# A change to a kernel

A Trainium2 kernel in Tile. Each change is traced through the code before it is run; then its result is given, and at the end why.

## The inputs

From the reference program:

~~~python
kernel_name = 'mk_seq_preln_d1_jaxref_r4_9ed6d1'
_drawn_inputs = setup_inputs
def setup_inputs(seed: int=0):
    np.random.seed(seed)
    _w = jnp.asarray
    def _L0_attn_setup():
        import jax, jax.numpy as jnp
        import numpy as np
        DIM = 256
        HEADS = 16
        DIM_HEAD = 64
        DIM_INNER = HEADS * DIM_HEAD
        def rms_norm(x, gamma):
            eps = 1e-12
            norm = jnp.maximum(jnp.linalg.norm(x, axis=-1, keepdims=True), eps)
            return x / norm * x.shape[-1] ** 0.5 * (gamma + 1.0)
        key = jax.random.key(seed)
        k1, k2, k3 = jax.random.split(key, 3)
        x = jax.random.normal(k1, (2, 512, DIM), dtype=jnp.float32)
        gamma = jnp.zeros((DIM,), dtype=jnp.float32)
        w_qkv = jax.random.normal(k2, (DIM, DIM_INNER * 3), dtype=jnp.float32) * DIM ** (-0.5)
        w_out = jax.random.normal(k3, (DIM_INNER, DIM), dtype=jnp.float32) * DIM_INNER ** (-0.5)
        return {'x': x, 'gamma': gamma, 'w_qkv': w_qkv, 'w_out': w_out}
    _L0_attn_in = _L0_attn_setup()
    def _L0_ffn_setup():
        import jax, jax.numpy as jnp
        import numpy as np
        NUM_EXPERTS = 8
        TOP_K = 2
        key = jax.random.key(seed)
        ks = jax.random.split(key, 4)
        B, S, H, F = (4, 1024, 256, 1024)
        x = jax.random.normal(ks[0], (B, S, H), dtype=jnp.float32)
        router_w = jax.random.normal(ks[1], (H, NUM_EXPERTS), dtype=jnp.float32) * 0.02
        w1 = jax.random.normal(ks[2], (H, F), dtype=jnp.float32) * 0.02
        b1 = jnp.zeros((F,), dtype=jnp.float32)
        w2 = jax.random.normal(ks[3], (F, H), dtype=jnp.float32) * 0.02
        b2 = jnp.zeros((H,), dtype=jnp.float32)
        return {'x': x, 'router_w': router_w, 'w1': w1, 'b1': b1, 'w2': w2, 'b2': b2}
    _L0_ffn_in = _L0_ffn_setup()
    _d = {'L0_attn_x': _L0_attn_in['x'], 'L0_attn_gamma': _L0_attn_in['gamma'], 'L0_attn_w_qkv': _L0_attn_in['w_qkv'], 'L0_attn_w_out': _L0_attn_in['w_out'], 'L0_ffn_router_w': _L0_ffn_in['router_w'], 'L0_ffn_w1': _L0_ffn_in['w1'], 'L0_ffn_b1': _L0_ffn_in['b1'], 'L0_ffn_w2': _L0_ffn_in['w2'], 'L0_ffn_b2': _L0_ffn_in['b2']}
    _x0 = _d['L0_attn_x']
    _d['L0_attn_x'] = jax.random.normal(jax.random.fold_in(jax.random.key(seed), 1), (8, 512, 256), dtype=_x0.dtype)
    del _x0
    return _d
def setup_inputs(seed=0):
    import zlib
    import numpy as np
    out = dict(_drawn_inputs(seed))
    spreads = {'L0_attn_gamma': (0.0, 0.416), 'L0_ffn_b1': (0.0, 0.1), 'L0_ffn_b2': (0.0, 0.1)}
    factors = {'L0_ffn_router_w': 8.0}
    for name, (base, spread) in spreads.items():
        noise = np.random.default_rng([zlib.crc32(name.encode()), seed]).standard_normal(out[name].shape)
        drawn = base * np.exp(spread * noise) if base else spread * noise
        out[name] = jnp.asarray(drawn.astype(out[name].dtype))
    for name, factor in factors.items():
        out[name] = (out[name] * factor).astype(out[name].dtype)
    return out
~~~

## The kernel

This version passes the check below. Parts that the changes do not touch are left out, as marked.

~~~python
from contextlib import ExitStack
from math import log
import concourse.bass as bass
import concourse.tile as tile
from concourse import mybir
from concourse.bass import ts
from concourse.masks import make_identity
from concourse._compat import with_exitstack
F32 = mybir.dt.float32
F32R = mybir.dt.float32r
F16 = mybir.dt.float16
U32 = mybir.dt.uint32
AF = mybir.ActivationFunctionType
ALU = mybir.AluOpType
AX = mybir.AxisListType
PSUM = bass.MemoryType.PSUM
DRAM = bass.MemoryType.DRAM
HEADS = 16
DH = 64
LN_EPS = 1e-5
NORM_EPS = 1e-12
P = 128
KEEP = False
PIN = 127
FREE = 1
RING = 4
SHIFT = 10
VW = 130
class Ordered:
    def __init__(self, tc, engine, on=False):
        self.tc, self.engine, self.on, self.last = tc, engine, on, None
    def __getattr__(self, name):
        method = getattr(self.engine, name)
        def issue(*args, **kw):
            i = method(*args, **kw)
            if self.on:
                if self.last is not None:
                    self.tc.add_manual_dep(
                        i.ins, self.last.name,
                        mybir.DependencyInfo(
                            mybir.DependencyClass.NoSync, mybir.DependencyReason.DATA
# ... lines 42 to 48 left out
    def __init__(self, tc):
        nc = tc.nc
        self.tensor = Ordered(tc, nc.tensor, True)
        self.vector, self.scalar = Ordered(tc, nc.vector), Ordered(tc, nc.scalar)
        self.gpsimd, self.sync = Ordered(tc, nc.gpsimd), Ordered(tc, nc.sync)
    def keep_order(self, on):
        for e in (self.vector, self.scalar, self.gpsimd, self.sync):
            e.on = on
# ... lines 57 to 70 left out
):
    nc = Core(tc)
    nc.keep_order(True)
    B, S, D = x.shape
    INNER = HEADS * DH
    NE = router_w.shape[1]
    NF = w1.shape[1] // P
    NT = S // P
    NC = D // P
    NP = HEADS // 2
    NTA = B * NT
    const = ctx.enter_context(tc.tile_pool(name="const", bufs=1))
    stat = ctx.enter_context(tc.tile_pool(name="stat", bufs=1))
    tiny = ctx.enter_context(tc.tile_pool(name="tiny", bufs=3))
    stage = ctx.enter_context(tc.tile_pool(name="stage", bufs=6))
    dram = ctx.enter_context(tc.tile_pool(name="dram", bufs=1, space=DRAM))
# ... lines 87 to 89 left out
    def load_x(b, queues=(nc.sync,)):
        xs[b] = const.tile([P, NT, D], F32, tag="x", name=f"x{b}", bufs=2)
        for i, q in enumerate(queues):
            rows = ts(i, NT // len(queues))
            q.dma_start(out=xs[b][:, rows, :], in_=xr[b][:, rows, :])
    def staged(name, src, eng, shape=(NC, 512)):
        t = stage.tile([P, *shape], F32, tag="stage", name=name)
        eng.dma_start(out=t, in_=src)
        return t
    wqkv_r = w_qkv.rearrange("(c p) f -> p c f", p=P)
    load_x(0, (nc.sync, nc.scalar))
    gam = const.tile([P, NC], F32, name="gam")
    nc.sync.dma_start(out=gam, in_=gamma.rearrange("(c p) -> p c", p=P))
    raw = {}
    for name, off, eng in (
        ("q0", 0, nc.scalar), ("k0", INNER, nc.sync), ("v0", 2 * INNER, nc.sync),
        ("v1", 2 * INNER + 512, nc.sync), ("q1", 512, nc.sync), ("k1", INNER + 512, nc.sync),
    ):
        raw[name] = staged(f"w_{name}", wqkv_r[:, :, off : off + 512], eng)
    load_x(1)
    w_r = const.tile([P, NC, NE], F32, name="w_r")
    nc.sync.dma_start(out=w_r, in_=router_w.rearrange("(c p) e -> p c e", p=P))
    b_1 = const.tile([P, NF], F32, name="b_1")
    nc.sync.dma_start(out=b_1, in_=b1.rearrange("(c p) -> p c", p=P))
    b_2 = const.tile([P, D], F32, name="b_2")
    nc.sync.dma_start(out=b_2, in_=b2.partition_broadcast(P))
    ident = const.tile([P, P], F32, name="ident")
    make_identity(tc.nc, ident)
    halves = const.tile([P, 2, NT], F32, name="halves")
    nc.vector.memset(halves[:, 0, :], -0.5)
    nc.vector.memset(halves[:, 1, :], 0.5)
    ones = const.tile([P, P], F32R, name="ones")
    nc.vector.memset(ones.bitcast(F32), 1.0)
    gam1 = const.tile([P, NC], F32, name="gam1")
    first = const.tile([P, 1], F32, name="first")
    nc.scalar.activation(first, ones[:, 0:1].bitcast(F32), AF.Exp)
    wqk = [const.tile([P, NC, HEADS, P], F32R, tag=f"big{i}", name=f"wqk{i}") for i in range(2)]
    wr = const.tile([P, NC, 2 * NE], F32R, name="wr")
    def split(hi, lo, src, eng):
        nc.scalar.copy(hi, src)
        eng.tensor_tensor(lo, src, hi.bitcast(F32), ALU.subtract)
    def part_qk(n, half, c):
        hs, cs = slice(half * 8, half * 8 + 8), ts("qk".index(n), DH)
        src = raw[f"{n}{half}"].rearrange("p c (h e) -> p c h e", e=DH)[:, c]
        return wqk[0][:, c, hs, cs], wqk[1][:, c, hs, cs], src
    x2d = [dram.tile([P, NT, D], F32, tag=f"x2_{b}", name=f"x2_{b}") for b in range(B)]
    yTd = [dram.tile([P, NC, 2, S], F32, tag=f"yT_{b}", name=f"yT_{b}") for b in range(B)]
    comb = stat.tile([P, B, NT], F32, name="comb")
    with ExitStack() as att:
        work = att.enter_context(tc.tile_pool(name="work", bufs=1))
        e_p = att.enter_context(tc.tile_pool(name="e", bufs=4))
        hl_p = att.enter_context(tc.tile_pool(name="hl", bufs=2))
        o_p = att.enter_context(tc.tile_pool(name="o", bufs=2))
        ps_a = att.enter_context(tc.tile_pool(name="ps_a", bufs=2, space=PSUM))
        ps_s = att.enter_context(tc.tile_pool(name="ps_s", bufs=2, space=PSUM))
        ps_o = att.enter_context(tc.tile_pool(name="ps_o", bufs=1, space=PSUM))
        ps_m = att.enter_context(tc.tile_pool(name="ps_m", bufs=3, space=PSUM))
        def ring(name):
            return [work.tile([P, S], F32R, tag=f"{name}{r}", name=f"{name}{r}") for r in range(RING)]
        KK, QQ, K1, QL = ring("KK"), ring("QQ"), ring("K1"), ring("QL")
        VT = [work.tile([P, HEADS, VW], F16, tag=f"VT{r}", name=f"VT{r}") for r in range(2 * NT)]
        wv = [work.tile([P, NC, INNER], F32R, tag=f"wv{i}", name=f"wv{i}") for i in range(2)]
        wo = [work.tile([P, NP, D], F32R, tag=f"wo{i}", name=f"wo{i}") for i in range(2)]
        MX = [work.tile([P, 32], F32, tag=f"MX{r}", name=f"MX{r}") for r in range(3)]
        xnT, O, OT, po, hl = {}, {}, {}, {}, {}
        def bank(name):
            return ps_m.tile([P, S], F32, tag="pm", name=name)
        scales, wsq = {}, {}
        def square_wv(c, j):
            if j not in wsq:
                wsq[j] = stage.tile([P, NC, 512], F32R, tag="stage", name=f"wsq{j}")
            nc.scalar.activation(
                wsq[j][:, c, :], raw[f"v{j}"][:, c, :], AF.Square, scale=gam1[:, c : c + 1]
            )
        def sum_wv():
            pn = bank("pn")
            for j in range(NP):
                for c in range(NC):
                    nc.tensor.matmul(
                        pn[:, 2 * j : 2 * j + 2], wsq[j // 4][:, c, ts(j % 4, P)], ones[:, 0:2],
                        start=(c == 0 and j == 0), stop=(c == NC - 1), skip_group_check=True,
                    )
            return pn[:, 0 : 2 * NP].rearrange("p (j two) -> p j two", two=2)[:, :, 0]
        def find_scales(pn):
            v = nc.vector
            n2 = stat.tile([P, NP], F32, name="n2")
            v.tensor_scalar(n2, pn, 1e-30, 1e36, ALU.max, ALU.min)
            u = stat.tile([P, NP], U32, name="u")
            v.tensor_scalar(u, n2.bitcast(U32), 23, None, ALU.logical_shift_right)
            v.tensor_scalar(u, u, 3, None, ALU.add)
            v.tensor_scalar(u, u, 1, None, ALU.logical_shift_right)
            s = stat.tile([P, NP], U32, name="s")
            v.tensor_scalar(s, u, -1, 202, ALU.mult, ALU.add)
            si = stat.tile([P, NP], U32, name="si")
            v.tensor_scalar(si, u, 52, None, ALU.add)
            v.tensor_scalar(s, s, 23, None, ALU.logical_shift_left)
            v.tensor_scalar(si, si, 23, None, ALU.logical_shift_left)
            scales["v"], scales["o"] = s.bitcast(F32), si.bitcast(F32)
        def spread_scales(j, eng):
            dg = stage.tile([P, 4, P], F32R, tag="stage", name=f"dg{j}")
            ps = bank(f"ps{j}")
            for i in range(4):
                k = 4 * j + i
                eng.tensor_scalar(dg[:, i, :], ident, scales["v"][:, k : k + 1], None, ALU.mult)
            for i in range(4):
                nc.tensor.matmul(ps[:, ts(i, P)], ones, dg[:, i, :], start=True, stop=True)
            return ps
        def scale_wv(c, j, ps):
            rv = raw[f"v{j}"][:, c, :]
            nc.vector.tensor_tensor(rv, rv, ps, ALU.mult)
        def split_wv(c, j, eng):
            cols = ts(j, 512)
            split(wv[0][:, c, cols], wv[1][:, c, cols], raw[f"v{j}"][:, c, :], eng)
        raw_o = {}
        def load_wo(j):
            wo_r = w_out.rearrange("(c p) d -> p c d", p=P)
            raw_o[j] = staged(f"w_o{j}", wo_r[:, ts(j, 4), :], nc.sync, (4, D))
        def split_wo(k):
            t = raw_o[k // 4][:, k % 4, :]
            nc.vector.tensor_scalar(t, t, scales["o"][:, k : k + 1], None, ALU.mult)
            split(wo[0][:, k, :], wo[1][:, k, :], t, nc.vector)
        def split_wr():
            hi, lo = wr[:, :, 0:NE], wr[:, :, NE : 2 * NE]
            split(hi, lo, w_r, nc.vector)
        norm1, norm2 = {}, {}
        def new_norm(norm, b, tag):
            norm[b] = [tiny.tile([P, NT], F32, tag=f"{n}{tag}", name=n) for n in ("nm", "ssq")]
        def square(nm, ssq, xt, t):
            sq = e_p.tile([P, D], F32, tag="e", name="sq")
            c = slice(t, t + 1)
            nc.scalar.activation(sq, xt[:, t, :], AF.Square, bias=nm[:, c], accum_out=ssq[:, c])
        def sums1(b, ts_):
            if b not in norm1:
                new_norm(norm1, b, 1)
            nm = norm1[b][0][:, ts_]
            nc.vector.tensor_reduce(nm, xs[b][:, ts_, :], AX.X, ALU.add)
            nc.vector.tensor_scalar_mul(nm, nm, -1.0 / D)
        def scale1(b):
            ssq = norm1[b][1]
            t = tiny.tile([P, 2, NT], F32, tag="pow1", name="pow1")
            nc.vector.tensor_scalar(t[:, 0, :], ssq, 1.0 / D, LN_EPS, ALU.mult, ALU.add)
            nc.vector.tensor_scalar_max(t[:, 1, :], ssq, 1e-30)
            nc.gpsimd.tensor_tensor(t, t, halves, ALU.pow)
            norm1[b] += [t[:, 1, :], t[:, 0, :]]
        def scale1_length(b):
            norm, rstd = norm1[b][2:]
            nc.vector.tensor_mul(norm, norm, rstd)
        def scale1_floor(b):
            nc.vector.tensor_scalar_max(norm1[b][2], norm1[b][2], NORM_EPS)
        def scale1_invert(b):
            nc.vector.reciprocal(norm1[b][2], norm1[b][2])
        def scale1_product(b):
            norm, rstd = norm1[b][2:]
            nc.vector.scalar_tensor_tensor(norm, rstd, float(D) ** 0.5, norm, ALU.mult, ALU.mult)
        SCALE1 = (scale1, scale1_length, scale1_floor, scale1_invert, scale1_product)
        xn = {}
        def normalize(norm, b, t, tag):
            if t == 0:
                xn[tag, b] = work.tile([P, NT, D], F32, tag="xn", name=f"{tag}{b}")
            nm, _, sc = norm[b][:3]
            c = slice(t, t + 1)
            nc.vector.tensor_scalar(
                xn[tag, b][:, t, :], xs[b][:, t, :], nm[:, c], sc[:, c], ALU.add, ALU.mult
            )
        def transpose_x(b, c):
            if c == 0:
                xnT[b] = work.tile([P, NC, 2, S], F32R, tag="xnT", name=f"xnT{b}")
            pt = bank("pt")
            for t in range(NT):
                nc.tensor.transpose(pt[:, ts(t, P)], xn["x", b][:, t, ts(c, P)], ident)
            g = gam1[:, c : c + 1]
            hi, lo = xnT[b][:, c, 0, :], xnT[b][:, c, 1, :]
            return (
                lambda: nc.scalar.activation(hi, pt, AF.Copy, scale=g),
                lambda: nc.vector.scalar_tensor_tensor(
                    lo, pt, g, hi.bitcast(F32), ALU.mult, ALU.subtract
                ),
            )
        PARTS = ((0, 0), (1, 0), (0, 1))
        def make_v(b, t, j):
            pm = bank("pv")
            k = 0
            for c in range(NC):
                for i, m in PARTS:
                    nc.tensor.matmul(
                        pm, xnT[b][:, c, i, ts(t, P)], wv[m][:, c, ts(j, 512)],
                        start=(k == 0), stop=(k == 3 * NC - 1),
                    )
                    k += 1
            vt = VT[(b % 2) * NT + t][:, 8 * j : 8 * j + 8, :]
            src = pm.rearrange("p (h e) -> p h e", e=DH)
            return (
                lambda: nc.scalar.copy(vt[:, :, 0:DH], src),
                lambda: nc.vector.tensor_tensor(
                    vt[:, :, DH + 2 : VW], src, vt[:, :, 0:DH], ALU.subtract
                ),
            )
        def qkv(g):
            b, h = divmod(g, HEADS)
            pm = bank("pqk")
            k = 0
            for c in range(NC):
                for i, m in PARTS:
                    nc.tensor.matmul(
                        pm, wqk[m][:, c, h, :], xnT[b][:, c, i, :],
                        start=(k == 0), stop=(k == 3 * NC - 1),
                    )
                    k += 1
            r = g % RING
            kk, qq, k1, ql = KK[r], QQ[r], K1[r], QL[r]
            def copy(dst, src):
                nc.sync.dma_start(out=dst.bitcast(F32), in_=src.bitcast(F32))
            def high():
                nc.scalar.copy(kk, pm)
                copy(qq[0:DH, :], kk[0:DH, :])
                copy(k1[0:DH, :], kk[DH:P, :])
                copy(qq[DH:P, :], kk[0:DH, :])
            def low():
                nc.vector.tensor_tensor(ql, pm, kk.bitcast(F32), ALU.subtract)
                copy(kk[0:DH, :], ql[DH:P, :])
            return high, low
        def find_max(g, t):
            r = g % RING
            pa = ps_a.tile([P, S], F32, tag="pa", name="pa")
            nc.tensor.matmul(pa, QQ[r][0:DH, ts(t, P)], K1[r][0:DH, :], start=True, stop=True)
            mx = MX[g % len(MX)]
            return lambda: nc.vector.tensor_reduce(
                mx[:, t : t + 1], pa, AX.X, ALU.max, negate=True
            )
        def place_max(g):
            mt = tiny.tile([32, P], F32, tag="mt", name=f"mt{g}")
            for i in range(4):
                nc.vector.transpose(mt[:, ts(i, 32)], MX[g % len(MX)][ts(i, 32), :])
            nc.vector.tensor_scalar_add(mt[0:NT, :], mt[0:NT, :], SHIFT * log(2.0) * DH**0.5)
            dst = QL[g % RING][DH : DH + 1, :].bitcast(F32)
            nc.sync.dma_start(out=dst.rearrange("o (t q) -> o t q", t=NT), in_=mt[0:NT, :])
        def scores(g, c):
            r = g % RING
            ps = ps_s.tile([P, S], F32, tag="ps", name="ps")
# ... lines 329 to 332 left out
            if c == 0:
                hl[g] = [
                    hl_p.tile([P, NT, S], F16, tag=f"e{i}", name=f"e{i}_{g}") for i in range(2)
                ]
            hi, lo = hl[g][0][:, c, :], hl[g][1][:, c, :]
            e = e_p.tile([P, S], F32, tag="e", name="e")
            def exp():
                nc.scalar.activation(e, ps, AF.Exp, scale=DH**-0.5)
                nc.scalar.activation(hi, ps, AF.Exp, scale=DH**-0.5)
            return exp, lambda eng: eng.tensor_tensor(lo, e, hi, ALU.subtract)
        def weigh(g, c):
            b, h = divmod(g, HEADS)
            if c == 0:
                po[g] = ps_o.tile([P, NT, P], F32, tag="po", name=f"po{g}")
# ... lines 347 to 357 left out
        def divide(g):
            h = g % HEADS
            hl.pop(g)
            rden = tiny.tile([P, NT, 1], F32, tag="rden", name="rden")
            nc.vector.reciprocal(rden, po[g][:, :, DH : DH + 1])
            if h % 2 == 0:
                O[g // 2] = o_p.tile([P, NT, P], F32, tag="O", name=f"O{g // 2}")
            nc.vector.tensor_tensor(
                O[g // 2][:, :, ts(h % 2, DH)], po.pop(g)[:, :, 0:DH],
                rden.to_broadcast([P, NT, DH]), ALU.mult,
            )
        def transpose_o(p):
            pt = bank("pot")
            for t in range(NT):
                nc.tensor.transpose(pt[:, ts(t, P)], O[p][:, t, :], ident)
            O.pop(p)
            OT[p] = stage.tile([P, 2, S], F32R, tag="stage", name=f"OT{p}")
            hi, lo = OT[p][:, 0, :], OT[p][:, 1, :]
            return (
                lambda: nc.scalar.copy(hi, pt),
                lambda: nc.vector.tensor_tensor(lo, pt, hi.bitcast(F32), ALU.subtract),
            )
        def project(b, half, t):
            pm = bank("pp")
            k = 0
# ... lines 383 to 396 left out
            def add():
                nc.vector.scalar_tensor_tensor(
                    xt, pm[:, :D], 1.0, xt, ALU.mult, ALU.add, accum_out=nm
                )
                nc.sync.dma_start(out=x2d[b][:, t, :], in_=xt)
                nc.vector.tensor_scalar_mul(nm, nm, -1.0 / D)
            return None, add
        def square1(b, t):
            square(*norm1[b][:2], xs[b], t)
        def square2(b, t):
            square(*norm2[b][:2], xs[b], t)
        def scale2(b):
            t = tiny.tile([P, NT], F32, tag="pow2", name="pow2")
            nc.vector.tensor_scalar(t, norm2[b][1], 1.0 / D, LN_EPS, ALU.mult, ALU.add)
            nc.gpsimd.tensor_tensor(t, t, halves[:, 0, :], ALU.pow)
            norm2[b].append(t)
        yTs, lgT = {}, {}
        def transpose_y(b, c):
# ... lines 415 to 417 left out
            yT = stage.tile([P, 2, S], F32R, tag="stage", name=f"yT{b}_{c}")
            yTs[b, c] = yT
            hi, lo = yT[:, 0, :], yT[:, 1, :]
            def high():
                nc.scalar.copy(hi, py)
                nc.sync.dma_start(out=yTd[b][:, c, 0], in_=hi.bitcast(F32))
            def low():
                nc.vector.tensor_tensor(lo, py, hi.bitcast(F32), ALU.subtract)
                nc.sync.dma_start(out=yTd[b][:, c, 1], in_=lo.bitcast(F32))
            return high, low
        def router_logits(b):
# ... lines 429 to 439 left out
            lgT[b] = e_p.tile([2 * NE, S], F32, tag="e", name="lgT")
            return lambda: nc.scalar.copy(lgT[b], pl[0 : 2 * NE, :]), None
        def transpose_logits(b):
            pr = bank("pr")
            for t in range(NT):
                nc.tensor.transpose(
                    pr[:, ts(t, 2 * NE)], lgT[b][:, ts(t, P)], ident[0 : 2 * NE, 0 : 2 * NE]
                )
            lg = tiny.tile([P, NT, 2 * NE], F32, tag="lg", name="lg")
            lgs[b] = lg
            return None, lambda: nc.vector.tensor_copy(lg, pr[:, 0 : NT * 2 * NE])
        lgs = {}
        def route(b):
            prob = tiny.tile([P, NT, NE], F32, tag="prob", name="prob")
            one = tiny.tile([P, NT, 1], F32, tag="one", name="one")
            best = tiny.tile([P, NT, 8], F32, tag="best", name="best")
            tops, v = best[:, :, 0:2], nc.vector
            ones8 = one.to_broadcast([P, NT, NE])
            def best_of(t):
                v.max(best[:, t, :], prob[:, t, :])
            return [
                lambda: v.tensor_tensor(
                    prob, lgs[b][:, :, 0:NE], lgs[b][:, :, NE : 2 * NE], ALU.add
                ),
                lambda: v.tensor_reduce(one, prob, AX.X, ALU.max),
                lambda: v.tensor_tensor(prob, prob, ones8, ALU.subtract),
                lambda: nc.scalar.activation(prob, prob, AF.Exp),
                lambda: v.tensor_reduce(one, prob, AX.X, ALU.add),
                lambda: v.reciprocal(one, one),
                lambda: v.tensor_tensor(prob, prob, ones8, ALU.mult),
                lambda: [best_of(t) for t in range(NT)],
                lambda: v.tensor_reduce(one, tops, AX.X, ALU.add),
                lambda: v.reciprocal(one, one),
                lambda: v.tensor_tensor(tops, tops, one.to_broadcast([P, NT, 2]), ALU.mult),
                lambda: v.tensor_reduce(comb[:, b, :], tops, AX.X, ALU.add),
            ]
        def both(fn, *args):
            for part in fn(*args):
                if part is not None:
                    part()
        for r in range(len(MX)):
            nc.gpsimd.memset(MX[r], 0.0)
        for r in range(RING):
            nc.gpsimd.memset(K1[r][DH : DH + 1, :].bitcast(F32), 1.0)
        for r in range(2 * NT):
            nc.gpsimd.memset(VT[r][:, :, DH : DH + 2], 1.0)
        for t in range(NT):
            sums1(0, slice(t, t + 1))
            square(*norm1[0], xs[0], t)
        nc.vector.tensor_scalar_add(gam1, gam, 1.0)
        scale1(0)
        for c in range(NC):
            split(*part_qk("q", 0, c), nc.vector)
        for c in range(NC):
            split(*part_qk("k", 0, c), nc.gpsimd)
        for fn in SCALE1[1:]:
            fn(0)
        for t in range(NT):
            normalize(norm1, 0, t, "x")
        for c in range(NC):
            square_wv(c, 0)
        for c in range(NC):
            both(transpose_x, 0, c)
        for c in range(NC):
            square_wv(c, 1)
        both(qkv, 0)
        pn = sum_wv()
        both(qkv, 1)
        find_scales(pn)
        for j in range(2):
            ps = spread_scales(j, nc.vector)
            for c in range(NC):
                scale_wv(c, j, ps)
            for c in range(NC):
                split_wv(c, j, (nc.vector, nc.gpsimd)[c])
        units = {}
        def at(slot, pos, fn, *args):
            units.setdefault((slot, pos), []).append((fn, args))
        bits = ([], [])
        def bit(row, slot, fn, *args):
            bits[row].append((slot, fn, args))
        def take(s, n=1):
            for row in bits:
                for _ in range(n):
                    if row and row[0][0] <= s:
                        _, fn, args = row.pop(0)
                        fn(*args)
        routes = {}
        def route_step(b, k):
            if k == 0:
                routes[b] = route(b)
            routes[b][k]()
        NH = B * HEADS
        for b in range(B):
            s0 = b * HEADS
            for p in range(NP - (b == B - 1)):
                at(s0 + 2 * p + 3, "a", transpose_o, b * NP + p)
            when = ((10, "a"), (10, "b"), (11, "b"), (12, "a"))
            if b == B - 1:
                when = ((12, "b"), (13, "b"), (14, "a"), (14, "b"))
            for t, (slot, pos) in enumerate(when):
                at(s0 + slot, pos, project, b, 0, t)
            for i in range(2 * NT):
                if b == 0:
                    at(-2 + i // 4, "b", make_v, b, i // 2, i % 2)
                else:
                    at(s0 - 3 + (i + 1) // 2, "ba"[i % 2], make_v, b, i // 2, i % 2)
            if b + 1 < B:
                for t, (slot, pos) in enumerate(((18, "a"), (18, "b"), (19, "b"), (20, "a"))):
                    at(s0 + slot, pos, project, b, 1, t)
                    bit(1, s0 + slot + (0.5 if pos == "a" else 1), square2, b, t)
                bit(1, s0 + 20.5, scale2, b)
                for t in range(NT):
                    bit(1, s0 + 20.5, normalize, norm2, b, t, "y")
                if b + 2 < B:
                    bit(1, s0 + 21, load_x, b + 2)
                for c in range(NC):
                    at(s0 + 23 + c, "ba"[c], transpose_y, b, c)
                at(s0 + 24, "b", router_logits, b)
                at(s0 + 26, "a", transpose_logits, b)
                for k in range(12):
                    bit(1, s0 + 26.5, route_step, b, k)
                for t in range(NT):
                    bit(0, s0 + 7, sums1, b + 1, slice(t, t + 1))
                    bit(0, s0 + 7, square1, b + 1, t)
                for fn in SCALE1:
                    bit(0, s0 + 7, fn, b + 1)
                for t in range(NT):
                    bit(0, s0 + 7, normalize, norm1, b + 1, t, "x")
                for c in range(NC):
                    at(s0 + 12, "ab"[c], transpose_x, b + 1, c)
        def run(slot, pos):
            later = []
            for fn, args in units.pop((slot, pos), []):
                parts = fn(*args)
                if slot < 0:
                    finish([parts])
                elif parts:
                    later.append(parts)
            return later
        def finish(later):
            for parts in later:
                for part in parts:
                    if part is not None:
                        part()
        yT, x2, hs, res, ffn_w, ffn_raw = {}, {}, {}, {}, {}, {}
        def load_w(n, j):
            if n not in ffn_w:
                shape = [P, 2, NC, NF * P] if n == 1 else [P, 2, NF, D]
                ffn_w[n] = const.tile(shape, F32R, tag=f"big{n - 1}", name=f"w{n}s")
            if n == 1:
                if j == 0:
                    ffn_raw[n] = work.tile([P, 2, NC, 512], F32, tag="xnT", name="w_1")
                t = ffn_raw[n][:, j]
                src = w1.rearrange("(c p) f -> p c f", p=P)[:, :, ts(j, 512)]
            else:
                pool, tag = ((const, "x"), (work, "xn"))[j]
                bufs = {"bufs": 2} if j == 0 else {}
                t = pool.tile([P, NT, D], F32, tag=tag, name=f"w_2{j}", **bufs)
                src = w2.rearrange("(c p) d -> p c d", p=P)[:, ts(j, 4), :]
            nc.sync.dma_start(out=t, in_=src)
            ffn_raw[n, j] = t
        def split_w(n, j, i, eng):
            w, t = ffn_w[n], ffn_raw[n, j]
            if n == 1:
                split(w[:, 0, i, ts(j, 512)], w[:, 1, i, ts(j, 512)], t[:, i, :], eng)
            else:
                r, q = slice(4 * j + 2 * i, 4 * j + 2 * i + 2), slice(2 * i, 2 * i + 2)
                split(w[:, 0, r, :], w[:, 1, r, :], t[:, q, :], eng)
        def load_y(b):
            yT[b] = []
            if b % 2:
                both_c = work.tile([P, NC, 2, S], F32R, tag="xnT", name=f"y_{b}")
            for c in range(NC):
                if b % 2:
                    t = both_c[:, c]
                else:
                    t = stage.tile([P, 2, S], F32R, tag="stage", name=f"y_{b}_{c}")
                nc.sync.dma_start(out=t.bitcast(F32), in_=yTd[b][:, c])
                yT[b].append(t)
        def load_x2(b):
            x2[b] = hl_p.tile([P, NT, D], F32, tag="e0", name=f"x2s_{b}")
            nc.sync.dma_start(out=x2[b], in_=x2d[b])
        def expand(b, f):
            if f < NT:
                t = work.tile([P, 2, S], F32R, tag=f"VT{b % 2 * NT + f}", name=f"h{b}_{f}")
                hs[b, f] = t[:, 0, :], t[:, 1, :]
            else:
                hs[b, f] = tuple(
                    work.tile([P, S], F32R, tag=f"{n}{f - NT}", name=f"{n}{b}_{f}")
                    for n in (("KK", "QQ"), ("K1", "QL"))[b % 2]
                )
            if f % 2 == 0:
                ph = ps_s.tile([P, S], F32, tag="ps", name="ph")
            else:
                ph = ps_a.tile([P, S], F32, tag="pa", name="ph")
# ... lines 636 to 643 left out
            h = e_p.tile([P, S], F32, tag="e", name="h")
            hi, lo = hs[b, f]
            def gelu():
                for dst in (h, hi):
                    nc.scalar.activation(dst, ph, AF.Gelu_apprx_tanh, bias=b_1[:, f : f + 1])
            return gelu, lambda: nc.vector.tensor_tensor(lo, h, hi.bitcast(F32), ALU.subtract)
        def contract(b, t):
            if t == 0:
                res[b] = hl_p.tile([P, NT, D], F32, tag="e1", name=f"res{b}")
# ... lines 653 to 661 left out
            r = res[b][:, t, :]
            nc.vector.tensor_tensor(r, pf[:, :D], b_2, ALU.add)
            nc.vector.scalar_tensor_tensor(
                r, r, comb[:, b, t : t + 1], x2[b][:, t, :], ALU.mult, ALU.add
            )
            nc.sync.dma_start(out=outr[b][:, t, :], in_=r)
        for j in range(2):
            at(NH - 4, "d", load_w, 1, j)
            at(NH - 4, "d", load_w, 2, j)
        for n in (1, 2):
            for j in range(2):
                for i in range(2):
                    if n == 1:
                        bit(1, NH - 2 + j * 0.5, split_w, n, j, i, nc.vector)
        at(NH - 1, "d", load_y, 0)
        for c in range(NC):
            bit(0, 0, split, *part_qk("q", 1, c), nc.vector)
            bit(0, 0, split, *part_qk("k", 1, c), nc.gpsimd)
        bit(0, 0, split_wr)
        for j in range(2):
            bit(0, 1, load_wo, j)
        for k in range(NP):
            bit(0, 2, split_wo, k)
        for row in bits:
            row.sort(key=lambda item: item[0])
        before, max3 = [], None
        for s in range(-2, NH + 1):
            if s == FREE:
                nc.keep_order(KEEP)
            if s == PIN:
                nc.keep_order(True)
            live = 0 <= s < NH
            ahead = 0 <= s + 2 < NH
            if live:
                exp0, low0 = scores(s, 0)
                exp1, low1 = scores(s, 1)
            if max3:
                max3()
                place_max(s + 1)
            finish(before)
            if live:
                exp0()
            if ahead:
                max0 = find_max(s + 2, 0)
            more = 1 < s + 3 < NH
            if more:
                high_qk, low_qk = qkv(s + 3)
# ... lines 709 to 732 left out
            if ahead:
                max2 = find_max(s + 2, 2)
            if 0 <= s - 1 < NH:
                for c in range(NT):
                    weigh(s - 1, c)
            if live:
                exp3()
                low3(nc.vector if s == NH - 1 else nc.gpsimd)
            if ahead:
                max2()
            take(s + 0.5)
            take(s + 0.5)
            run(s, "d")
            before = run(s, "b")
            if 0 <= s - 1 < NH:
                divide(s - 1)
            max3 = find_max(s + 2, 3) if ahead else None
            take(s + 0.7)
        finish(before)
        take(NH + 9, 99)
        b = B - 1
        tail = []
        for t in range(NT):
            tail += [(split_w, 2, t // 2, t % 2, nc.vector), (both, project, b, 1, t)]
        tail += [(square2, b, t) for t in range(NT)] + [(scale2, b), None, None]
        tail += [(normalize, norm2, b, t, "y") for t in range(NT)] + [None, None]
        for c in range(NC):
            tail += [(both, transpose_y, b, c), None]
        tail += [(both, router_logits, b), None, None, (both, transpose_logits, b), None]
        tail += [(route_step, b, k) for k in range(12)]
        nc.scalar.activation(first, ones[:, 0:1].bitcast(F32), AF.Gelu_apprx_tanh)
        first_rows = expand(0, 0)
        both(transpose_o, NH // 2 - 1)
        finish([first_rows])
        def step(fn, *args):
            fn(*args)
            if tail:
                item = tail.pop(0)
                if item is not None:
                    item[0](*item[1:])
        for bb in range(B + 1):
# ... lines 774 to 784 left out
_INS = [
# ... lines 786 to 788 left out
_OUTS = [((8, 512, 256), "float32")]
def kernel(**inputs):
# ... lines 791 to 796 left out
    arrays, args = {}, []
    for name in _INS:
        a = _np.ascontiguousarray(inputs[name])
        arrays[f"in_{name}_dram"] = a
        args.append(
            nc.dram_tensor(
# ... lines 803 to 805 left out
    for i, (shape, dtype) in enumerate(_OUTS):
        dt = _mybir.dt.from_np(_np.dtype(dtype))
        args.append(nc.dram_tensor(f"out_{i}_dram", shape, dt, kind="ExternalOutput").ap())
# ... lines 809 to 814 left out
~~~

## The check

Each version is built for the chip and then run in the instruction-level simulator with its race detector on. The run must end, and the outputs must be finite and agree with the reference within bounds. A version can fail by a data race, a semaphore race, a deadlock, NaN or inf, wrong values, a read of memory that it has not written, or a refusal by the build. The simulator fills memory that was never written with NaN and refuses most reads of bytes that still belong to an earlier tile. Tile gives a tile its slot at its first write; tiles of one tag take their slots in the order in which the code first writes them, while other ready work may be reordered; a deadlock over slots is found when the kernel is built. The race detector takes semaphore waits and drains, with what follows from them, as order. Queue order serves between TensorE's matmuls and transposes, except in the row-tile case below; on another engine it does not order a compute instruction's write after an earlier compute instruction's read, whatever the distance. It also counts as data races, when nothing orders them, two engines on one PSUM bank and 32-partition quadrant, reads included; two matmuls from different row tiles of one tiling mode into one bank and quadrant; and two Pool instructions in which different Q7 cores both read or both write the same 16 partitions, the cores being counted from each operand's start partition. A wait on an engine's compute instruction covers its earlier compute instructions. Most reads of SBUF or PSUM bytes last written under another tensor's name are refused, padding included.

## Change 1, to the kernel above

~~~diff
--- before.py
+++ after.py
@@ -22,7 +22,15 @@
 P = 128
 KEEP = False
 PIN = 127
-FREE = 1
+FREE = 3
+V1 = 4
+WARM = 40
+FIRST, LAST_FIRST, SECOND = (9.5, 10.5, 11.5, 12), (12.5, 13.5, 14, 14.5), (2, 3.5, 4, 5.5)
+V_LOW, V_HIGH = (-2.5, -1.5, -1, 0), (1.5, 6, 7, 8)
+YT, SUMS, SSTEP = 8, 7, 0
+L1 = 5
+S1 = 0
+LX, LW, LV, LB, F2 = 6, 4, 1, 21, 5
 RING = 4
 SHIFT = 10
 VW = 130
@@ -108,11 +116,12 @@
         raw[name] = staged(f"w_{name}", wqkv_r[:, :, off : off + 512], eng)
     load_x(1)
     w_r = const.tile([P, NC, NE], F32, name="w_r")
-    nc.sync.dma_start(out=w_r, in_=router_w.rearrange("(c p) e -> p c e", p=P))
     b_1 = const.tile([P, NF], F32, name="b_1")
-    nc.sync.dma_start(out=b_1, in_=b1.rearrange("(c p) -> p c", p=P))
     b_2 = const.tile([P, D], F32, name="b_2")
-    nc.sync.dma_start(out=b_2, in_=b2.partition_broadcast(P))
+    def load_small():
+        nc.sync.dma_start(out=w_r, in_=router_w.rearrange("(c p) e -> p c e", p=P))
+        nc.sync.dma_start(out=b_1, in_=b1.rearrange("(c p) -> p c", p=P))
+        nc.sync.dma_start(out=b_2, in_=b2.partition_broadcast(P))
     ident = const.tile([P, P], F32, name="ident")
     make_identity(tc.nc, ident)
     halves = const.tile([P, 2, NT], F32, name="halves")
@@ -122,12 +131,14 @@
     nc.vector.memset(ones.bitcast(F32), 1.0)
     gam1 = const.tile([P, NC], F32, name="gam1")
     first = const.tile([P, 1], F32, name="first")
+    cold = const.tile([P, 256], F16, name="cold")
+    nc.gpsimd.memset(cold, 0.0)
     nc.scalar.activation(first, ones[:, 0:1].bitcast(F32), AF.Exp)
     wqk = [const.tile([P, NC, HEADS, P], F32R, tag=f"big{i}", name=f"wqk{i}") for i in range(2)]
     wr = const.tile([P, NC, 2 * NE], F32R, name="wr")
     def split(hi, lo, src, eng):
         nc.scalar.copy(hi, src)
-        eng.tensor_tensor(lo, src, hi.bitcast(F32), ALU.subtract)
+        return lambda: eng.tensor_tensor(lo, src, hi.bitcast(F32), ALU.subtract)
     def part_qk(n, half, c):
         hs, cs = slice(half * 8, half * 8 + 8), ts("qk".index(n), DH)
         src = raw[f"{n}{half}"].rearrange("p c (h e) -> p c h e", e=DH)[:, c]
@@ -161,56 +172,59 @@
             nc.scalar.activation(
                 wsq[j][:, c, :], raw[f"v{j}"][:, c, :], AF.Square, scale=gam1[:, c : c + 1]
             )
-        def sum_wv():
-            pn = bank("pn")
-            for j in range(NP):
+        def sum_wv(j):
+            pn = bank(f"pn{j}")
+            for i in range(4):
                 for c in range(NC):
                     nc.tensor.matmul(
-                        pn[:, 2 * j : 2 * j + 2], wsq[j // 4][:, c, ts(j % 4, P)], ones[:, 0:2],
-                        start=(c == 0 and j == 0), stop=(c == NC - 1), skip_group_check=True,
+                        pn[:, 2 * i : 2 * i + 2], wsq[j][:, c, ts(i, P)], ones[:, 0:2],
+                        start=(c == 0 and i == 0), stop=(c == NC - 1), skip_group_check=True,
                     )
-            return pn[:, 0 : 2 * NP].rearrange("p (j two) -> p j two", two=2)[:, :, 0]
-        def find_scales(pn):
+            return None, lambda: find_scales(j, pn[:, 0:8].rearrange("p (i two) -> p i two", two=2))
+        def find_scales(j, pn):
             v = nc.vector
-            n2 = stat.tile([P, NP], F32, name="n2")
-            v.tensor_scalar(n2, pn, 1e-30, 1e36, ALU.max, ALU.min)
-            u = stat.tile([P, NP], U32, name="u")
+            n2 = stat.tile([P, 4], F32, name=f"n2_{j}")
+            v.tensor_scalar(n2, pn[:, :, 0], 1e-30, 1e36, ALU.max, ALU.min)
+            u = stat.tile([P, 4], U32, name=f"u_{j}")
             v.tensor_scalar(u, n2.bitcast(U32), 23, None, ALU.logical_shift_right)
             v.tensor_scalar(u, u, 3, None, ALU.add)
             v.tensor_scalar(u, u, 1, None, ALU.logical_shift_right)
-            s = stat.tile([P, NP], U32, name="s")
+            s = stat.tile([P, 4], U32, name=f"s_{j}")
             v.tensor_scalar(s, u, -1, 202, ALU.mult, ALU.add)
-            si = stat.tile([P, NP], U32, name="si")
+            si = stat.tile([P, 4], U32, name=f"si_{j}")
             v.tensor_scalar(si, u, 52, None, ALU.add)
             v.tensor_scalar(s, s, 23, None, ALU.logical_shift_left)
             v.tensor_scalar(si, si, 23, None, ALU.logical_shift_left)
-            scales["v"], scales["o"] = s.bitcast(F32), si.bitcast(F32)
-        def spread_scales(j, eng):
-            dg = stage.tile([P, 4, P], F32R, tag="stage", name=f"dg{j}")
+            scales[j] = s.bitcast(F32), si.bitcast(F32)
+        diag = {}
+        def place_scales(j):
+            diag[j] = stage.tile([P, 4, P], F32R, tag="stage", name=f"dg{j}")
+            for i in range(4):
+                nc.scalar.activation(
+                    diag[j][:, i, :], ident, AF.Copy, scale=scales[j][0][:, i : i + 1]
+                )
+        def spread_scales(j):
             ps = bank(f"ps{j}")
             for i in range(4):
-                k = 4 * j + i
-                eng.tensor_scalar(dg[:, i, :], ident, scales["v"][:, k : k + 1], None, ALU.mult)
-            for i in range(4):
-                nc.tensor.matmul(ps[:, ts(i, P)], ones, dg[:, i, :], start=True, stop=True)
-            return ps
+                nc.tensor.matmul(ps[:, ts(i, P)], ones, diag[j][:, i, :], start=True, stop=True)
+            return None, lambda: [scale_wv(c, j, ps) for c in range(NC)]
         def scale_wv(c, j, ps):
             rv = raw[f"v{j}"][:, c, :]
             nc.vector.tensor_tensor(rv, rv, ps, ALU.mult)
         def split_wv(c, j, eng):
             cols = ts(j, 512)
-            split(wv[0][:, c, cols], wv[1][:, c, cols], raw[f"v{j}"][:, c, :], eng)
+            return split(wv[0][:, c, cols], wv[1][:, c, cols], raw[f"v{j}"][:, c, :], eng)
         raw_o = {}
         def load_wo(j):
             wo_r = w_out.rearrange("(c p) d -> p c d", p=P)
             raw_o[j] = staged(f"w_o{j}", wo_r[:, ts(j, 4), :], nc.sync, (4, D))
         def split_wo(k):
             t = raw_o[k // 4][:, k % 4, :]
-            nc.vector.tensor_scalar(t, t, scales["o"][:, k : k + 1], None, ALU.mult)
-            split(wo[0][:, k, :], wo[1][:, k, :], t, nc.vector)
+            nc.vector.tensor_scalar(t, t, scales[k // 4][1][:, k % 4 : k % 4 + 1], None, ALU.mult)
+            return split(wo[0][:, k, :], wo[1][:, k, :], t, nc.vector)
         def split_wr():
             hi, lo = wr[:, :, 0:NE], wr[:, :, NE : 2 * NE]
-            split(hi, lo, w_r, nc.vector)
+            return split(hi, lo, w_r, nc.vector)
         norm1, norm2 = {}, {}
         def new_norm(norm, b, tag):
             norm[b] = [tiny.tile([P, NT], F32, tag=f"{n}{tag}", name=n) for n in ("nm", "ssq")]
@@ -477,6 +491,9 @@
             for part in fn(*args):
                 if part is not None:
                     part()
+        warm = bank("warm")
+        for i in range(WARM):
+            nc.tensor.matmul(warm[:, 0:256], cold[:, 0:P], cold, start=True, stop=True)
         for r in range(len(MX)):
             nc.gpsimd.memset(MX[r], 0.0)
         for r in range(RING):
@@ -488,42 +505,87 @@
             square(*norm1[0], xs[0], t)
         nc.vector.tensor_scalar_add(gam1, gam, 1.0)
         scale1(0)
-        for c in range(NC):
-            split(*part_qk("q", 0, c), nc.vector)
-        for c in range(NC):
-            split(*part_qk("k", 0, c), nc.gpsimd)
+        lows = [split(*part_qk("q", 0, c), nc.vector) for c in range(NC)]
+        lows += [split(*part_qk("k", 0, c), nc.gpsimd) for c in range(NC)]
+        for low in lows:
+            low()
         for fn in SCALE1[1:]:
             fn(0)
         for t in range(NT):
             normalize(norm1, 0, t, "x")
         for c in range(NC):
             square_wv(c, 0)
-        for c in range(NC):
-            both(transpose_x, 0, c)
+        parts = [transpose_x(0, c) for c in range(NC)]
+        for high, _ in parts:
+            high()
+        for _, low in parts:
+            low()
+        _, scales0 = sum_wv(0)
+        high0, low0 = qkv(0)
+        scales0()
+        for t in range(NT):
+            sums1(1, slice(t, t + 1))
+        high1, low1 = qkv(1)
+        high0()
+        place_scales(0)
+        low0()
+        _, scale0 = spread_scales(0)
+        high1()
+        for t in range(NT):
+            square1(1, t)
+        high2, low2 = qkv(2)
+        low1()
+        scale0()
+        lows = [split_wv(c, 0, (nc.vector, nc.gpsimd)[c]) for c in range(NC)]
+        for low in lows:
+            low()
+        maxes = [find_max(0, t) for t in range(2)]
+        v0 = make_v(0, 0, 0)
+        high2()
+        maxes[0]()
+        maxes[1]()
+        maxes = [find_max(0, t) for t in range(2, NT)]
+        v1 = make_v(0, 1, 0)
+        v0[0]()
+        maxes[0]()
+        maxes[1]()
+        place_max(0)
+        low2()
+        v0[1]()
+        max0 = find_max(1, 0)
+        v2 = make_v(0, 2, 0)
+        v1[0]()
+        max0()
+        v1[1]()
+        max1 = find_max(1, 1)
+        v3 = make_v(0, 3, 0)
+        v2[0]()
+        max1()
+        v2[1]()
+        max2 = find_max(1, 2)
+        max2()
+        max3 = find_max(1, 3)
         for c in range(NC):
             square_wv(c, 1)
-        both(qkv, 0)
-        pn = sum_wv()
-        both(qkv, 1)
-        find_scales(pn)
-        for j in range(2):
-            ps = spread_scales(j, nc.vector)
-            for c in range(NC):
-                scale_wv(c, j, ps)
-            for c in range(NC):
-                split_wv(c, j, (nc.vector, nc.gpsimd)[c])
         units = {}
         def at(slot, pos, fn, *args):
             units.setdefault((slot, pos), []).append((fn, args))
         bits = ([], [])
         def bit(row, slot, fn, *args):
             bits[row].append((slot, fn, args))
+        held = []
         def take(s, n=1):
+            last = held[:]
+            held.clear()
             for row in bits:
                 for _ in range(n):
                     if row and row[0][0] <= s:
                         _, fn, args = row.pop(0)
-                        fn(*args)
+                        rest = fn(*args)
+                        if rest:
+                            held.append(rest)
+            for rest in last:
+                rest()
         routes = {}
         def route_step(b, k):
             if k == 0:
@@ -534,47 +596,44 @@
             s0 = b * HEADS
             for p in range(NP - (b == B - 1)):
                 at(s0 + 2 * p + 3, "a", transpose_o, b * NP + p)
-            when = ((10, "a"), (10, "b"), (11, "b"), (12, "a"))
-            if b == B - 1:
-                when = ((12, "b"), (13, "b"), (14, "a"), (14, "b"))
-            for t, (slot, pos) in enumerate(when):
-                at(s0 + slot, pos, project, b, 0, t)
-            for i in range(2 * NT):
-                if b == 0:
-                    at(-2 + i // 4, "b", make_v, b, i // 2, i % 2)
-                else:
-                    at(s0 - 3 + (i + 1) // 2, "ba"[i % 2], make_v, b, i // 2, i % 2)
+            for t, slot in enumerate(FIRST if b < B - 1 else LAST_FIRST):
+                at(s0 + slot // 1, "ab"[slot % 1 > 0], project, b, 0, t)
+            for t in range(NT):
+                if b > 0:
+                    slot = V_LOW[t]
+                    at(s0 + slot // 1, "ab"[slot % 1 > 0], make_v, b, t, 0)
+                slot = V_HIGH[t] if b else V1 + t + 0.5
+                at(s0 + slot // 1, "ab"[slot % 1 > 0], make_v, b, t, 1)
             if b + 1 < B:
-                for t, (slot, pos) in enumerate(((18, "a"), (18, "b"), (19, "b"), (20, "a"))):
-                    at(s0 + slot, pos, project, b, 1, t)
-                    bit(1, s0 + slot + (0.5 if pos == "a" else 1), square2, b, t)
-                bit(1, s0 + 20.5, scale2, b)
+                for t, slot in enumerate(SECOND):
+                    at(s0 + 16 + slot // 1, "ab"[slot % 1 > 0], project, b, 1, t)
+                    bit(1, s0 + 16 + slot + 0.5, square2, b, t)
+                n = s0 + 16.5 + SECOND[-1]
+                bit(1, n, scale2, b)
                 for t in range(NT):
-                    bit(1, s0 + 20.5, normalize, norm2, b, t, "y")
+                    bit(1, n, normalize, norm2, b, t, "y")
                 if b + 2 < B:
-                    bit(1, s0 + 21, load_x, b + 2)
+                    bit(1, s0 + LB, load_x, b + 2)
                 for c in range(NC):
-                    at(s0 + 23 + c, "ba"[c], transpose_y, b, c)
-                at(s0 + 24, "b", router_logits, b)
-                at(s0 + 26, "a", transpose_logits, b)
+                    at(s0 + 16 + YT + c, "ba"[c], transpose_y, b, c)
+                at(s0 + 16 + YT + 1, "b", router_logits, b)
+                at(s0 + 16 + YT + 3, "a", transpose_logits, b)
                 for k in range(12):
-                    bit(1, s0 + 26.5, route_step, b, k)
+                    bit(1, s0 + 16 + YT + 3.5, route_step, b, k)
+                for t in range(NT if b else 0):
+                    bit(0, s0 + SUMS + SSTEP * t, sums1, b + 1, slice(t, t + 1))
+                    bit(0, s0 + SUMS + SSTEP * t, square1, b + 1, t)
+                for fn in SCALE1:
+                    bit(0, s0 + (SUMS if b else L1), fn, b + 1)
                 for t in range(NT):
-                    bit(0, s0 + 7, sums1, b + 1, slice(t, t + 1))
-                    bit(0, s0 + 7, square1, b + 1, t)
-                for fn in SCALE1:
-                    bit(0, s0 + 7, fn, b + 1)
-                for t in range(NT):
-                    bit(0, s0 + 7, normalize, norm1, b + 1, t, "x")
+                    bit(0, s0 + (SUMS if b else L1), normalize, norm1, b + 1, t, "x")
                 for c in range(NC):
                     at(s0 + 12, "ab"[c], transpose_x, b + 1, c)
         def run(slot, pos):
             later = []
             for fn, args in units.pop((slot, pos), []):
                 parts = fn(*args)
-                if slot < 0:
-                    finish([parts])
-                elif parts:
+                if parts:
                     later.append(parts)
             return later
         def finish(later):
@@ -602,10 +661,12 @@
         def split_w(n, j, i, eng):
             w, t = ffn_w[n], ffn_raw[n, j]
             if n == 1:
-                split(w[:, 0, i, ts(j, 512)], w[:, 1, i, ts(j, 512)], t[:, i, :], eng)
+                return split(w[:, 0, i, ts(j, 512)], w[:, 1, i, ts(j, 512)], t[:, i, :], eng)
             else:
                 r, q = slice(4 * j + 2 * i, 4 * j + 2 * i + 2), slice(2 * i, 2 * i + 2)
-                split(w[:, 0, r, :], w[:, 1, r, :], t[:, q, :], eng)
+                return split(w[:, 0, r, :], w[:, 1, r, :], t[:, q, :], eng)
+        def both_w(*args):
+            split_w(*args)()
         def load_y(b):
             yT[b] = []
             if b % 2:
@@ -677,15 +738,21 @@
         for c in range(NC):
             bit(0, 0, split, *part_qk("q", 1, c), nc.vector)
             bit(0, 0, split, *part_qk("k", 1, c), nc.gpsimd)
-        bit(0, 0, split_wr)
+        bit(0, 4, split_wr)
+        at(S1, "b", sum_wv, 1)
+        bit(1, S1 + 1.1, place_scales, 1)
+        at(S1 + 1, "b", spread_scales, 1)
+        for c in range(NC):
+            bit(1, S1 + 2.1, split_wv, c, 1, (nc.vector, nc.gpsimd)[c])
         for j in range(2):
-            bit(0, 1, load_wo, j)
+            at(LW + LV * j, "d", load_wo, j)
+        at(3, "d", load_small)
         for k in range(NP):
-            bit(0, 2, split_wo, k)
+            bit(0, F2, split_wo, k)
         for row in bits:
             row.sort(key=lambda item: item[0])
-        before, max3 = [], None
-        for s in range(-2, NH + 1):
+        before = [v3]
+        for s in range(NH + 1):
             if s == FREE:
                 nc.keep_order(KEEP)
             if s == PIN:
@@ -750,10 +817,11 @@
             take(s + 0.7)
         finish(before)
         take(NH + 9, 99)
+        take(NH + 9)
         b = B - 1
         tail = []
         for t in range(NT):
-            tail += [(split_w, 2, t // 2, t % 2, nc.vector), (both, project, b, 1, t)]
+            tail += [(both_w, 2, t // 2, t % 2, nc.vector), (both, project, b, 1, t)]
         tail += [(square2, b, t) for t in range(NT)] + [(scale2, b), None, None]
         tail += [(normalize, norm2, b, t, "y") for t in range(NT)] + [None, None]
         for c in range(NC):
~~~

### Trace

**Step 1. The diff in order.**
- Constants: `FREE` 1→3, plus slot tables.
- `load_small`: DMAs of `w_r`, `b_1`, `b_2` move into a function.
- `cold` ([P,256] F16, const) is added; `split` now returns its subtract.
- `sum_wv(j)`, `find_scales(j)`, `place_scales`, `spread_scales`: one half (4 columns) at a time; `stat` names carry `_j`; `diag` in tag `stage`.
- `split_wv`, `split_wo`, `split_wr`, `split_w` return lambdas; `both_w` runs both parts.
- `warm`: 40 matmuls into one `pm` bank.
- Prologue: slots -2 and -1 unrolled by hand, using `pm` (3), `pa` (2), `stage` (6).
- `take` keeps returned parts in `held`.
- Unit and bit slots move; the main loop starts at 0 with `before = [v3]`; one more `take(NH + 9)`.

**Step 2. `load_small`.** `at(3, "d", load_small)` runs at s=3. The first reader, `split_wr`, is `bit(0, 4, ...)`, so it cannot be taken before s=4. `b_1` and `b_2` are read only by the FFN after the loop. The writes come first.

**Step 3. `pm` banks before the loop.** Order: warm, pt0, pt1 (three held). Warm has no reader, so it frees after its matmuls. Both highs and lows run before pn0. Then pqk0; `scales0()` reads pn0; pqk1; `high0`, `low0`; ps0; `high1`; pqk2. At that point pqk1, ps0 and pqk2 are held: three of three. `low1()` and `scale0()` free two. v0 makes two, v1 three (pqk2, pv0, pv1), and `low2()`, `v0[1]()` come before v2. v3 leaves pv2 and pv3. Every fourth bank finds all accessors of an earlier one already written in the code, so strict order has no cycle here.

**Step 4. `pa` and the scores.** Two `find_max` banks are open at most, and both maxima run before the next pair. `place_max(0)` follows all four maxima and follows `low0()`, which writes all of QL[0], so row 64 is not overwritten afterwards. At s=0 `max3()` and `place_max(s + 1)` serve head 1. `qkv(2)` precedes `find_max(2, 0)`. Nothing from slots -2 and -1 is lost.

**Step 5. `stage` slots.** The six raw tiles fill it. `lows` finish q0 and k0 before wsq0; dg0 takes the other slot. wsq1 comes after `sum_wv(0)` and `split_wv(.,0)`. dg1 comes at s=1, OT0 at 3, `w_o` at 4 and 5. At slot 9: OT0–OT3 and two `w_o` make six. `split_wo` must finish before OT4 at 11, or at least not depend on it; it reads only `raw_o` and `scales`. At 21: OT4–OT9 are six, and the project at 21 "b" frees four. At 25: OT8–OT11 plus two yT are six, and `router_logits` at 25 "b" comes next. It fits.

**Step 6. Value scales.** `sum_wv(1)` runs at (0,"b"), and its lambda at `finish(before)` in s=1. `place_scales` at 1.1 is row 1's head, taken by `take(1.5)` at the latest, before `run(1, "b")` calls `spread_scales`. `scale_wv` follows in s=2's `finish`, before any take of at least 2.1. `split_wv` parts finish by s=3; `make_v(0,0,1)` is at 4 "b". In `sum_wv`, one start clears the bank; i=1..3 find clear bits at c=0 and overwrite, then add at c=1, as the Trainium skill's page on PSUM states. `AF.Copy` with a per-partition scale is the form `transpose_x` uses, and ScalarE may read and write SBUF here.

**Step 7. Do `n2_j`, `u_j`, `s_j`, `si_j` share a slot between j=0 and 1?** `si_0` is read by `split_wo` from slot 5, while `si_1` is written at slot 1 under kept order. Sharing one buffer would deadlock. No `tag` is given; the names differ by j. A default tag drawn from the given name separates them; one drawn from the Python variable would not. The printed lines do not settle it; the explicit distinct `name` is the tile's name, so separation is the likelier reading.

**Step 8. Space.** Per partition: x 8192, big 32768, stage 24576, rings 32768, VT 33280, wv 16384, wo 16384, xnT 8192, xn 4096, e 8192, hl 16384, O 4096, MX 384: 205696. Other const 2400 plus cold 512; stat 128+256; tiny 3×1280=3840. Total 212832, against about 208 KiB. It fits with next to nothing to spare at 32-byte padding, if left-out lines allocate nothing.

**Step 9. `split_wo` before `project`.** Row 0 from slot 5: five SCALE1, four normalize, eight `split_wo`. With only the three visible takes per slot, `split_wo(3)` is index 12, the first `take(9.5)`; its low runs in the second, before `run(9, "b")` projects half 0. `split_wo(7)` ends by slot 10 or 11; half 1 starts at 18. `normalize(1)` ends before `transpose_x` at 12. The body of `project` is partly left out.

**Step 10. `load_x(b + 2)` at s0+21.** Now n = s0+16.5+5.5 = s0+22, so row 1 issues the xs[2] DMA before `square2(0,3)` and `normalize(norm2, 0, ...)` read xs[0], whose slot xs[2] needs (bufs=2). Does it deadlock? Sync and vector are unordered from s=3 through 126, so the DMA stays pending while those reads run and release xs[0]. None of them needs xs[2]. The last such load is at s=101, before `PIN`. It is late rather than stuck.

**Step 11. V, xn and held parts.** `V_LOW` ends at s0 "a", before `weigh(s0)` at s0+1; `V_HIGH` ends at s0+8, before head 8 is weighed at s0+9. Slot 12 "a" pairs a project with `transpose_x`: two banks beside pqk, three held. xn y0 is transposed at 24 and 25; x2's normalize stands 13 items after slot 23 on an unordered engine. The final `take(NH + 9)` flushes whatever `held` still has, so the lows of `split_w` for n=1 precede `expand`.

**Step 12. Weighing.** No access was found that precedes its write. The riskiest new access is the xs[2] load ahead of xs[0]'s readers; `nc.keep_order(KEEP)` at `FREE` closes it. What stays open is the tag default of step 7 and the tight fit of step 8. The forecast is a pass.

Verdict before the run: it passes the check (chance of passing: 70 in 100).

### Result

The version passed the check.

## Why change 1 passed

A near version deadlocked:

~~~text
DeadlockException: Deadlock detected!
Tile pqk_258 (needed by I-259, InstMatmult from kernel.py::37) is waiting for a slot of tag 'pm' of pool 'ps_m' (bufs=3); all of that tag's slots are held by pn0_249, pt_239, pt_244.
If the tiles on a line above must be live at the same time, raise bufs= for their tag or give some of them another tag.
  line 868, in kernel: with _tile.TileContext(nc, schedule_with_timeline_sim=True) as tc:
~~~

From that version to this one (the hunks that bear on the fault; 5 others are left out):

~~~diff
--- before.py
+++ after.py
@@ -510,11 +517,13 @@
             square_wv(c, 0)
         parts = [transpose_x(0, c) for c in range(NC)]
-        _, scales0 = sum_wv(0)
-        high0, low0 = qkv(0)
         for high, _ in parts:
             high()
         for _, low in parts:
             low()
+        _, scales0 = sum_wv(0)
+        high0, low0 = qkv(0)
         scales0()
+        for t in range(NT):
+            sums1(1, slice(t, t + 1))
         high1, low1 = qkv(1)
         high0()
~~~

The easiest break is the three-slot `pm` ring in the unrolled prologue. With both `pt` banks and `pn0` open the ring is full, so at least one of them must be drained before `qkv(0)` opens its bank. In this version `parts = [transpose_x(0, c) for c in range(NC)]` is followed by both `high()` and both `low()`, and only then by `_, scales0 = sum_wv(0)` and `high0, low0 = qkv(0)`. Both `pt` accessor sets, and the writes of `xnT[0]`, therefore precede `qkv(0)` in the code.

The near version called `sum_wv(0)` and `qkv(0)` between the transposes and those loops. Its message says `pqk_258`, needed by `I-259`, waits for tag `pm` (`bufs=3`), held by `pn0_249`, `pt_239` and `pt_244`: two transposes and the norm sum. None had been drained by a line written earlier.

The message does not name the rest of the cycle. Likely, the `qkv(0)` matmuls read `xnT[0]` ahead of the `high`/`low` that write it, so those writes wait on the matmuls, while the matmuls wait for the `pt` slots that the same `high`/`low` release. The rule comes from the message and the code: when all of a tag's slots are held, a tile gets a slot only once some holder's accessors are done. The build found this, so no program existed.

On a chip. No chip run of this version is shown, and a pass in the simulator leaves that open.

The trace in hindsight. The forecast was right. Step 3 decided it: "Both highs and lows run before pn0" is exactly the order the near version lacked. The recount of step 8 gives 212832 bytes against about 208 KiB, with next to nothing spare. In step 9, `split_wo(3)` is index 12 of the items from slot 5, so with three takes a slot it falls in the first `take(9.5)`. Step 3 did not note that `qkv(0)` also needs `xnT[0]` written first. The pass settles step 7 (no deadlock between the `_0` and `_1` scale tiles) and step 8's fit, and step 10's late `load_x` does not hang. Steps 5, 9 and 11 rest partly on left-out `project`, `router_logits` and unseen takes.

To carry over. When a prologue is unrolled so that producers return their evacuations as closures, list the open PSUM tiles of each tag at every new tile and, where they fill the tag's slots, check that the closures which drain at least one of them are called before it; check too that those which write the next matmul's operands are called before it.
